# A change to a kernel

A Trainium2 kernel in raw Bass. Each change is traced through the code before it is run; then its result is given, and at the end why.

## The inputs

From the reference program:

~~~python
kernel_name = 'mk_sandwich_d1_jaxref_r8_cf1b76'
~~~

The reference program's inputs, by name, type and shape:

~~~text
L0_attn_x: float32 [16, 256, 256]
L0_attn_W_Q: float32 [16, 256, 128]
L0_attn_W_K: float32 [16, 256, 128]
L0_attn_W_V: float32 [16, 256, 128]
L0_attn_W_O: float32 [16, 128, 256]
L0_attn_b_Q: float32 [16, 128]
L0_attn_b_K: float32 [16, 128]
L0_attn_b_V: float32 [16, 128]
L0_attn_b_O: float32 [256]
L0_ffn_gate_W_packed: int32 [2048, 128]
L0_ffn_gate_scales: float32 [2048, 8]
L0_ffn_up_W_packed: int32 [2048, 128]
L0_ffn_up_scales: float32 [2048, 8]
L0_ffn_down_W_packed: int32 [256, 1024]
L0_ffn_down_scales: float32 [256, 64]
~~~

## The kernel

This version passes the check below. Parts that the changes do not touch are left out, as marked.

~~~python
import concourse.bass as bass
from concourse import mybir
from contextlib import ExitStack
F32 = mybir.dt.float32
F32R = mybir.dt.float32r
I32 = mybir.dt.int32
F16 = mybir.dt.float16
ALU = mybir.AluOpType
ACT = mybir.ActivationFunctionType
P = 128
D = 256
KT = D // P
HEADS = 16
E = 128
SEQ = 256
CHUNK = 512
TT = CHUNK // P
TOKENS = 16 * SEQ
NCH = TOKENS // CHUNK
HG = 4
EPS = 1e-5
MASKED = -100000.0 * float(E) ** 0.5
SCALE = float(E) ** -0.5
MLP = 2048
# ... lines 25 to 31 stand in the diff
    return (a, h), (b, h if a == "q" else h + 1)
PAIRS = [both("q", "k", 0), both("q", "k", 1), both("v", "v", 0), both("v", "v", 2),
         both("q", "k", 2), both("q", "k", 3)]
for h in range(0, HEADS - HG, HG):
    PAIRS += [both("o", "o", h), both("q", "k", h + 4), both("q", "k", h + 5), both("o", "o", h + 2),
              both("v", "v", h + 4), both("v", "v", h + 6), both("q", "k", h + 6),
# ... lines 38 to 50 stand in the diff
    def add(self, ins, by=1):
        ins.then_inc(self.sem, by)
        self.value += by
        return self.value
def split_count(kind, h):
    return 1 + [(kind, h) in pair for pair in PAIRS].index(True)
STEPS_ALL = NCH * HEADS
# ... lines 58 to 82 stand in the diff
    return kind == "v" and m % 2 == 1
def full_key(n, kind, m):
    if kind == "xT":
# ... lines 86 to 89 left out
def full_places():
    place = {("xT", 0, 0): 0, ("xT", 0, 1): 1, ("q", 0): 2, ("k", 0): 3}
    gates, late, at = {}, [], len(place)
    for n, kind, m in STEPS:
        if kind == "gu" and m < 2:
            gates[m] = at
# ... lines 96 to 102 stand in the diff
            place[key] = at
            at += 1
    return place, gates, late
PLACE, GATES, LATE = full_places()
# ... lines 107 to 109 left out
def bank_of(key):
    return PLACE[key] % FB
def nth(key):
    return ORDER[PLACE[key]] + 1
def split(key):
    return SPLITS[PLACE[key]] + 1
def copied(key):
    return COPIES[PLACE[key]] + 1
class Memory:
    def __init__(self, nc, ctx):
        def sb(name, shape, dt=F32):
            return ctx.enter_context(nc.sbuf_tensor(name, shape, dt))
        self.ident = sb("ident", [P, P])
        self.power = sb("power", [P, TT])
        self.mask = sb("mask", [P, SEQ])
# ... lines 125 to 128 left out
        self.wv_p = [big[:, s, qk_size:].rearrange("p (h k e) -> p h k e", k=KT, e=E)
                     for s in range(2)]
        self.w4_all = [big[:, s, :].rearrange("p (n r e) -> p n r e", r=2, e=P) for s in range(2)]
        self.wo_p = [sb(f"wo_{s}", [P, HEADS, D], F32R) for s in ("hi", "lo")]
        self.raw = sb("w_raw", [P, RAW, 2, D])
        self.bias_q = sb("bias_q", [P, HEADS])
        self.bias_k = sb("bias_k", [P, HEADS])
        self.bias_v = sb("bias_v", [P, HEADS])
        self.bias_o = sb("bias_o", [P, D])
        self.x_in = sb("x_in", [P, TT, D])
# ... lines 139 to 159 stand in the diff
        self.w4 = sb("w4", [P, 2, P])
        self.w4_hi = sb("w4_hi", [P, 2, P], F32R)
        self.stats = sb("stats", [P, TT, 6])
        self.mv = sb("mv", [P, TT, 2])
        self.var_eps = sb("var_eps", [P, TT])
        self.rstd = sb("rstd", [P, TT])
# ... lines 166 to 181 stand in the diff
            return [p[:, h].rearrange("p m k e -> p m (k e)") for p in self.wqk_p]
        if kind == "v":
            return [p[:, h:h + 2].rearrange("p h k e -> p h (k e)") for p in self.wv_p]
        return [p[:, h:h + 2] for p in self.wo_p]
class Signals:
    def __init__(self, nc, ctx):
        def sem(name):
            return ctx.enter_context(nc.semaphore(name))
        self.w = [sem(f"w_loaded{i}") for i in range(RAW)]
        self.w_hi = sem("w_hi")
        self.w_split = sem("w_split")
# ... lines 193 to 198 stand in the diff
        self.w4_stored = sem("w4_stored")
        self.w4_all = [sem(f"w4_loaded{q}") for q in range(NT // 2)]
# ... lines 201 to 207 left out
        self.full = sem("full_ready")
        self.hi = sem("full_hi")
        self.lo = sem("full_lo")
        self.late = sem("v_late_copied")
        self.scores = sem("scores_ready")
        self.masked = sem("masked_ready")
# ... lines 214 to 222 stand in the diff
        self.out_used = sem("out_evacuated")
        self.dve = sem("dve_chain")
        self.pool = sem("pool_chain")
        self.xT = sem("x1nT_ready")
# ... lines 227 to 229 left out
        self.up = sem("up_ready")
        self.sq = sem("square_ready")
        self.arg = sem("tanh_argument_ready")
        self.tanh = sem("tanh_ready")
        self.inter = sem("inter_ready")
# ... lines 235 to 245 left out
def y_norm(c):
    return 2 * NCH + 2 * c + (1 if c < NCH else 0)
def y_next_norm(c):
    return 2 * NCH + 2 * c + 2
# ... lines 250 to 265 stand in the diff
        last = (6 * q + 5) // 2
        sp.wait_ge(s.full, nth(("k", (NCH - 1) * HEADS + min(last, HEADS - 1))))
        if last >= HEADS:
            sp.wait_ge(s.full, nth(("v", STEPS_ALL // HG - 1, TT - 1)))
        sp.wait_ge(s.w4_stored, 32 * (6 * q + 6))
        for part in range(2):
# ... lines 272 to 277 left out
    def next_x(c, src):
        sp.wait_ge(s.xn, c + 1)
        sp.dma_start(mem.x_in[:], src).then_inc(s.x, 16)
    def finish(c):
# ... lines 282 to 303 stand in the diff
        if n == 1:
            bq, bk, bv, bo = biases
            for dst, src in ((mem.bias_q, bq), (mem.bias_k, bk), (mem.bias_v, bv)):
# ... lines 307 to 312 left out
    for n in range(STEPS_ALL):
        c, j = n // HEADS, n % HEADS
# ... lines 315 to 328 stand in the diff
                    load_w4(q)
    def finish_y(c):
        sp.wait_ge(s.y, c + 1)
        dst = chunk(out_v, c - 1) if c else chunk(x1_v, NCH - 1)
        sp.dma_start(dst, mem.stream[:]).then_inc(s.y_stored, 16)
        if c < NCH:
            sp.dma_start(mem.x_res[:], chunk(x1_v, c)).then_inc(s.yres, 16)
    sp.wait_ge(s.stored, 16 * (NCH - 1))
    for c in range(NCH):
        if c == NCH - 2:
            sp.wait_ge(s.y_stored, 16)
        if c < NCH - 1:
# ... lines 341 to 344 left out
            sp.dma_start(mem.x_in[:], chunk(x1_v, c + 1)).then_inc(s.x, 16)
        if c == NCH - 1:
            sp.wait_ge(s.y_stored, 16)
# ... lines 348 to 382 stand in the diff
                       scale=GELU_C * GELU_A).then_inc(s.tanh, 1)
    def inter_hi(n, j):
        act.wait_ge(s.inter, n + 1)
        act.activation(mem.iT[j % 4][0], mem.act_v[j % 2], ACT.Copy).then_inc(s.iT_hi, 1)
    def weights_hi(n):
        act.wait_ge(s.w[n % RAW], 16 * (n // RAW + 1))
        act.activation(mem.parts_of(PAIRS[n])[0], mem.raw[:, n % RAW], ACT.Copy).then_inc(s.w_hi, 1)
    weights_hi(0)
    for kt in range(KT):
# ... lines 392 to 414 stand in the diff
                full(count, mem.v[0][:, m // 2, :], bank).then_inc(s.hi, 1)
            elif kind == "z":
                full(count, mem.zT[0][:], bank, mem.bias_v[:, h:h + 1]).then_inc(s.hi, 1)
# ... lines 418 to 437 stand in the diff
        elif kind == "gu":
# ... lines 439 to 444 left out
    for c, j, kind, m in MLP_STEPS:
# ... lines 446 to 463 left out
def tensor_program(nc, pe, mem, s):
    def three(out, a, b, start, stop, skip=False):
        nc.tensor.matmul(out, a[0], b[0], start=start, stop=False, skip_group_check=skip)
        nc.tensor.matmul(out, a[0], b[1], start=False, stop=False, skip_group_check=skip)
        return nc.tensor.matmul(out, a[1], b[0], start=False, stop=stop, skip_group_check=skip)
    def bank_free(place):
        before = place - FB
        if before in COPIES:
# ... lines 472 to 474 left out
    def project(bank, h, which):
        for kt in range(KT):
            last = three(bank[:], [p[:, h, which, kt, :] for p in mem.wqk_p],
                         [p[:, kt, :] for p in mem.xnT], kt == 0, kt == KT - 1)
        last.then_inc(s.full, 1)
    def transpose_x(src, kt, bank):
        for t in range(TT):
# ... lines 482 to 504 stand in the diff
    pe.wait_ge(s.xn, 1)
    for kt in range(KT):
        transpose_x(mem.stream, kt, mem.fbank[bank_of(("xT", 0, kt))]).then_inc(s.full, 1)
    pe.wait_ge(s.lo, KT)
    pe.wait_ge(s.w_split, split_count("k", 0))
    for m, kind in enumerate("qk"):
        key = (kind, 0)
# ... lines 512 to 516 left out
    for n, kind, m in STEPS:
        c, j, h = n // HEADS, n % HEADS, m % HEADS
        if kind in FULLS:
            key = full_key(n, kind, m)
            bank = mem.fbank[bank_of(key)]
            bank_free(PLACE[key])
        if kind in ("q", "k"):
# ... lines 524 to 528 left out
        elif kind == "xT":
            if m == 0:
# ... lines 531 to 542 stand in the diff
            pe.wait_ge(s.lo, split(("k", m)))
# ... lines 544 to 548 left out
        elif kind == "z":
            if m % HG == 0:
# ... lines 551 to 563 stand in the diff
            pe.wait_ge(s.lo, split(("z", m)))
            if h == 0 and m:
                pe.wait_ge(s.out_used, m // HEADS)
# ... lines 567 to 575 left out
        elif kind == "gu":
            if m == 0:
# ... lines 578 to 586 stand in the diff
        if kind == "xT":
            pe.wait_ge(s.inter, c * NT + NT - 3)
            pe.wait_ge(s.xn, NCH + 2 + c)
# ... lines 590 to 604 stand in the diff
            if m == 0:
                pe.wait_ge(s.out_used, NCH)
# ... lines 607 to 616 left out
def vector_program(dve, mem, s):
    chain = Tally(s.dve)
    xn, x_in, x_res = mem.stream, mem.x_in, mem.x_res
    def after(ins):
        chain.add(ins)
        dve.wait_ge(s.dve, chain.value)
    def full(n, dst, hi, bank, bias=None):
        dve.wait_ge(s.hi, n)
        if bias is None:
            ins = dve.tensor_tensor(dst, bank, hi.bitcast(F32), ALU.subtract)
# ... lines 627 to 646 stand in the diff
        after(last)
# ... lines 648 to 656 left out
    def finish_x1(part, c):
        if part in (0, 1):
            stats_of(xn, 2 * part)
        elif part == 2:
            moments()
        elif part in (3, 4):
            dve.wait_ge(s.rstd, x1_norm(c))
            after(standardise(xn, xn, 2 * (part - 3)))
        else:
            t = 2 * (part - 5)
            dve.wait_ge(s.xres, c * 16)
            dve.tensor_tensor(xn[:, t:t + 2, :], xn[:, t:t + 2, :], x_res[:, t:t + 2, :],
                              ALU.add).then_inc(s.res_used, 1)
    def norm_next_x(part, c):
        if part in (0, 1):
            dve.wait_ge(s.x, c * 16 + 32)
            stats_of(x_in, 2 * part)
        elif part == 2:
            moments()
        else:
            dve.wait_ge(s.rstd, next_norm(c))
            if c:
                dve.wait_ge(s.stored, c * 16)
# ... lines 680 to 731 stand in the diff
        stats_of(x_in, t)
# ... lines 733 to 735 left out
        last = standardise(xn, x_in, t)
    last.then_inc(s.xn, 1)
    for kt in range(KT):
# ... lines 739 to 795 stand in the diff
            for i in range(2):
# ... lines 797 to 802 left out
    def finish_y(part, c):
        if part in (0, 1):
            if c:
                dve.wait_ge(s.down_used, c)
            stats_of(y, 2 * part)
            if part == 1:
                moments()
        elif part in (2, 3):
            dve.wait_ge(s.rstd, y_norm(c))
            after(standardise(y, y, 2 * (part - 2)))
        else:
            t = 2 * (part - 4)
            if c:
                dve.wait_ge(s.yres, c * 16)
            else:
                dve.wait_ge(s.xres, NCH * 16)
            last = dve.tensor_tensor(y[:, t:t + 2, :], y[:, t:t + 2, :], x_res[:, t:t + 2, :],
                                     ALU.add)
            if part == 5:
                last.then_inc(s.y, 1)
    def norm_next_y(part, c):
        if part in (0, 1):
# ... lines 825 to 828 left out
        elif part in (2, 3):
# ... lines 830 to 833 left out
    def between(c, j):
        if j < 6:
            finish_y(j, c)
        elif 7 <= j < 11 and c < NCH - 1:
            norm_next_y(j - 7, c)
    for c, j, kind, m in MLP_STEPS:
        n = c * NT + m
        if kind == "xT":
            for kt in range(KT):
                dve.wait_ge(s.xT_hi, c * KT + kt + 1)
                dve.tensor_tensor(mem.xnT[1][:, kt, :], (mem.gbank, mem.hbank)[kt][0][:],
                                  mem.xnT[0][:, kt, :].bitcast(F32),
                                  ALU.subtract).then_inc(s.xT_lo, 1)
        elif kind == "gu":
            argument(n, m)
# ... lines 849 to 857 stand in the diff
    pool.memset(mem.ident[:], 0.0).then_inc(s.pool, 1)
    pool.memset(mem.mask[:], 0.0).then_inc(s.pool, 1)
# ... lines 860 to 867 left out
    chain = Tally(s.pool, 2)
    def roots(count):
        pool.wait_ge(s.var, count)
# ... lines 871 to 887 stand in the diff
        pool.tensor_tensor(lo, mem.raw[:, n % RAW], hi.bitcast(F32),
                           ALU.subtract).then_inc(s.w_split, 1)
# ... lines 890 to 892 left out
    def inter_lo(n, j):
        pool.wait_ge(s.iT_hi, n + 1)
        hi, lo = mem.iT[j % 4]
        pool.tensor_tensor(lo, mem.act_v[j % 2], hi.bitcast(F32),
                           ALU.subtract).then_inc(s.iT_lo, 1)
# ... lines 898 to 928 stand in the diff
    inter_lo(NCH * NT - 1, NT - 1)
    roots(y_norm(NCH))
def block_kernel(nc, x, w_pairs, bq, bk, bv, bo, words, scales, out):
    x_v = x.rearrange("b (t p) d -> p (b t) d", p=P)
    out_v = out.rearrange("b (t p) d -> p (b t) d", p=P)
    x1 = nc.dram_tensor("x1_scratch", (TOKENS, D), F32, kind="Internal").ap()
# ... lines 935 to 950 stand in the diff
        @block.vector
        def _(dve):
            vector_program(dve, mem, s)
        @block.gpsimd
        def _(pool):
            pool_program(pool, mem, s)
def kernel(**inputs):
# ... lines 958 to 964 left out
    for kind in "qkv":
# ... lines 966 to 969 left out
    def columns(kind):
        gate, up = (given[f"ffn_{m}_{kind}"].reshape(q, P, 2, -1).transpose(3, 0, 2, 1)
                    for m in ("gate", "up"))
        down = given[f"ffn_down_{kind}"].reshape(2, P, q, -1).transpose(3, 2, 0, 1)
        gate_up = _np.stack([gate, up], axis=3).reshape(gate.shape[0], q, 4, P)
# ... lines 975 to 993 left out
~~~

## The check

Each version is built for the chip and then run in the instruction-level simulator with its race detector on. The run must end, and the outputs must be finite and agree with the reference within bounds. A version can fail by a data race, a semaphore race, a deadlock, NaN or inf, wrong values, a read of memory that it has not written, or a refusal by the build. The simulator fills memory that was never written with NaN and refuses most reads of bytes that still belong to an earlier tile. The race detector takes semaphore waits and drains, with what follows from them, as order. Queue order serves between TensorE's matmuls and transposes, except in the row-tile case below; on another engine it does not order a compute instruction's write after an earlier compute instruction's read, whatever the distance. It also counts as data races, when nothing orders them, two engines on one PSUM bank and 32-partition quadrant, reads included; two matmuls from different row tiles of one tiling mode into one bank and quadrant; and two Pool instructions in which different Q7 cores both read or both write the same 16 partitions, the cores being counted from each operand's start partition. A wait on an engine's compute instruction covers its earlier compute instructions. Most reads of SBUF or PSUM bytes last written under another tensor's name are refused, padding included.

## Change 1, to the kernel above

~~~diff
--- before.py
+++ after.py
@@ -25,7 +25,6 @@
 NT = MLP // P
 BLK = 32
 PIECES = 3 * NT
-PPS = PIECES // NCH
 GELU_C = 0.7978845608028654
 GELU_A = 0.044715
 def both(a, b, h):
@@ -38,13 +37,19 @@
               both("q", "k", h + 7)]
 PAIRS += [both("o", "o", HEADS - HG), both("o", "o", HEADS - 2)]
 FIRST_PAIRS = 4
+def piece_of_step(n):
+    c, j = n // HEADS, n % HEADS
+    if c and j in W4_SLOTS:
+        piece = (c - 1) * len(W4_SLOTS) + W4_SLOTS.index(j)
+        return piece if piece < PIECES else None
+    return None
 def pairs_of_step(n):
     first = FIRST_PAIRS + 2 * n
     return range(first, min(first + 2, len(PAIRS)))
 RAW = 2
 FB, UB = 3, 3
-W4_SLOTS = [1, 3, 5, 7, 9, 11]
-X1_ROOTS, NEXT_ROOTS = 5, 11
+W4_SLOTS = [1, 3, 5, 7, 9, 11, 13]
+X1_ROOTS, NEXT_ROOTS = 6, 13
 class Tally:
     def __init__(self, sem, value=0):
         self.sem, self.value = sem, value
@@ -58,25 +63,31 @@
 def step_plan(n):
     last = STEPS_ALL - 1
     if n == last:
-        return [("gu", 0), ("T", n), ("pT", n - 1), ("out", n - 2), ("z", n - 1), ("gu", 1)]
+        return [("gu", 0), ("T", n), ("out", n - 3), ("z", n - 2), ("pT", n - 1), ("gu", 1)]
     if n == last + 1:
-        return [("out", n - 2), ("pT", n - 1), ("z", n - 1), ("gu", 2), ("out", n - 1)]
-    plan = [("q", n + 1), ("T", n), ("k", n + 1)]
+        return [("out", n - 3), ("z", n - 2), ("pT", n - 1), ("gu", 2), ("out", n - 2),
+                ("z", n - 1), ("gu", 3), ("out", n - 1)]
+    plan = [("q", n + 1), ("k", n + 1), ("T", n)]
+    if n % HEADS == HEADS - 2:
+        plan += [("xT", 0)]
+    if n > 2:
+        plan += [("out", n - 3)]
+    if n % HEADS == HEADS - 2:
+        plan += [("xT", 1)]
+    if n > 1:
+        plan += [("z", n - 2)]
     if n > 0:
         plan += [("pT", n - 1)]
-    if n % HEADS == HEADS - 2:
-        plan += [("xT", 0)]
-    if n > 1:
-        plan += [("out", n - 2)]
-    if n % HEADS == HEADS - 2:
-        plan += [("xT", 1)]
-    plan += [("scores", n + 1)]
-    if n > 0:
-        plan += [("z", n - 1)]
-    if n % HG == 0:
-        plan += [("v", t) for t in range(TT)]
-    return plan
+    values = [("v", t) for t in range(TT)] if n % HG == 1 else []
+    return plan + (values + [("scores", n + 1)] if n == 1 else [("scores", n + 1)] + values)
 STEPS = [(n, kind, m) for n in range(STEPS_ALL + 1) for kind, m in step_plan(n)]
+def vector_steps():
+    for n in range(STEPS_ALL + 1):
+        plan = step_plan(n)
+        if n > 1 and ("scores", n + 1) in plan:
+            plan.remove(("z", n - 2))
+            plan.insert(plan.index(("scores", n + 1)) + 1, ("z", n - 2))
+        yield from ((n, kind, m) for kind, m in plan)
 FULLS = ("q", "k", "v", "z", "xT")
 LAST_Z = ("z", STEPS_ALL - 1)
 def whole(kind, m):
@@ -96,7 +107,7 @@
             at += 1
         elif kind in FULLS:
             key = full_key(n, kind, m)
-            if key == LAST_Z:
+            if kind == "z" and n == STEPS_ALL:
                 at = place["z", m - 1] + FB
             if whole(kind, m):
                 late.append(at)
@@ -139,21 +150,21 @@
         self.x_res = sb("x_res", [P, TT, D])
         self.stream = sb("stream", [P, TT, D])
         self.xnT = [sb(f"xnT_{s}", [P, KT, CHUNK], F32R) for s in ("hi", "lo")]
-        self.q_both = [sb(f"qT{i}", [P, 2, CHUNK], F32R) for i in range(2)]
-        self.k_both = [sb(f"kT{i}", [P, 2, CHUNK], F32R) for i in range(2)]
-        self.qT = [[q[:, s, :] for s in range(2)] for q in self.q_both]
-        self.kT = [[k[:, s, :] for s in range(2)] for k in self.k_both]
+        self.qT = [[sb(f"qT{i}_{s}", [P, 2, P], F32R) for s in ("hi", "lo")] for i in range(2)]
+        self.kT = [[sb(f"kT{i}_{s}", [P, CHUNK], F32R) for s in ("hi", "lo")] for i in range(2)]
+        self.q_early = [sb(f"q_early{i}", [P, 2, P]) for i in range(2)]
+        self.k_early = [sb(f"k_early{i}", [P, 2, P]) for i in range(2)]
         self.v = [sb(f"v_{s}", [P, TT // 2, HG * E], F32R) for s in ("hi", "lo")]
         self.v_late = sb("v_late", [P, TT // 2, HG * E])
         rows = sb("probs", [P, 2 * CHUNK])
         self.probs = [rows[:, b * 384:(b + 1) * 384] for b in range(2)]
-        self.pT = [[sb(f"pT{b}_{s}", [P, SEQ], F32R) for s in ("hi", "lo")] for b in range(2)]
-        self.turned = [sb(f"turned{b}", [P, 4, 3, 32]) for b in range(2)]
-        self.back = [[sb(f"back{i}{b}", [P, 4, 3, 32]) for b in range(2)] for i in range(2)]
+        self.pT = [sb(f"pT_{s}", [P, 2, 2, P], F32R) for s in ("hi", "lo")]
+        self.turned = sb("turned", [P, 4, 3, 2, 32])
+        self.back = [sb(f"back{i}", [P, 4, 3, 2, 32]) for i in range(2)]
         self.zT = [sb(f"zT_{s}", [P, CHUNK], F32R) for s in ("hi", "lo")]
         self.nmax = [[sb(f"nmax{i}{b}", [P, 2]) for b in range(2)] for i in range(2)]
-        self.sums = [[sb(f"sums{i}{b}", [P, 2]) for b in range(2)] for i in range(2)]
-        self.rsum = [[sb(f"rsum{i}{b}", [P, 2]) for b in range(2)] for i in range(2)]
+        self.sums = [sb(f"sums{i}", [P, 4]) for i in range(2)]
+        self.rsum = [sb(f"rsum{i}", [P, 4]) for i in range(2)]
         self.words = sb("words", [P, P], I32)
         self.spread = sb("spread", [P, P], I32)
         self.scale = sb("scale", [P, P])
@@ -166,16 +177,15 @@
         raw = self.raw[:].rearrange("p a b d -> p (a b d)")
         self.th = [raw[:, i * CHUNK:(i + 1) * CHUNK] for i in range(2)]
         self.act_v = [rows[:, i * CHUNK:(i + 1) * CHUNK] for i in range(2)]
-        self.iT = [*self.qT, *self.kT]
+        self.iT = [*([p[:] for p in k] for k in self.kT), *([p[:, i, :] for p in self.v]
+                                                            for i in range(2))]
         def bank(name, shape):
             return ctx.enter_context(nc.psum_tensor(name, shape, F32))
         self.fbank = [bank(f"fbank{i}", [P, 512]) for i in range(FB)]
         self.ubank = [bank(f"ubank{i}", [P, 512]) for i in range(UB)]
         self.obank = [bank(f"obank{i}", [P, 2, D]) for i in range(2)]
-        units = 2 * STEPS_ALL
-        self.gbank = [*(self.fbank[GATES[i] % FB] for i in range(2)), self.ubank[(units - 1) % UB]]
-        self.hbank = [*(self.ubank[(units - 3 + i) % UB] for i in range(2)),
-                      self.fbank[bank_of(LAST_Z)]]
+        self.gbank = [*(self.fbank[GATES[i] % FB] for i in range(2)), self.fbank[bank_of(LAST_Z)]]
+        self.hbank = [self.ubank[(2 * STEPS_ALL - UB + i) % UB] for i in range(3)]
     def parts_of(self, pair):
         (kind, h), _ = pair
         if kind == "q":
@@ -193,6 +203,7 @@
         self.bias = sem("bias_loaded")
         self.const = sem("const_ready")
         self.words = sem("words_loaded")
+        self.spread = sem("words_spread")
         self.w4 = sem("w4_dequantised")
         self.w4_hi = sem("w4_hi")
         self.w4_lo = sem("w4_lo")
@@ -214,9 +225,9 @@
         self.exp = sem("exp_ready")
         self.rsum = sem("sums_inverted")
         self.probs = sem("probs_ready")
-        self.turned = [sem(f"probs{b}_turned") for b in range(2)]
-        self.sent = [sem(f"turned{b}_stored") for b in range(2)]
-        self.back = [sem(f"turned{b}_back") for b in range(2)]
+        self.turned = sem("probs_turned")
+        self.sent = sem("turned_stored")
+        self.back = sem("turned_back")
         self.pT_hi = sem("pT_hi")
         self.pT_lo = sem("pT_lo")
         self.out = sem("out_ready")
@@ -250,16 +261,23 @@
 def mlp_plan(c, j):
     ahead = [("gu", j + 2)] if c < NCH - 1 or j + 2 < NT else []
     if c == 0 and j < 2:
-        ahead = [("gu", 3)] if j == 0 else []
+        ahead = []
     if j == NT - 3:
         return ahead + ([("xT", 0)] if c < NCH - 1 else []) + [("down", j)]
     if j == NT - 2:
         return [("down", j)] + ahead
     return ahead + [("down", j)]
 MLP_STEPS = [(c, j, kind, m) for c in range(NCH) for j in range(NT) for kind, m in mlp_plan(c, j)]
-def slot(m):
-    return 1 if m % NT == NT - 1 else m % NT % 3
-def load_program(sp, mem, s, x_v, w_pairs, biases, w4_v, x1_v, turned_v, out_v):
+def slot(n):
+    c, m = n // NT, n % NT
+    if c == 0 and m < 4:
+        return m % 2
+    if c == 0:
+        return (m - 2) % 3 if m < NT - 2 else m - NT + 3
+    return 1 if m == NT - 1 else m % 3
+def before_in_slot(n):
+    return next((i for i in range(n - 1, -1, -1) if slot(i) == slot(n)), None)
+def load_program(sp, mem, s, x_v, w_pairs, biases, words_v, scales_v, w4_v, x1_v, turned_v, out_v):
     def chunk(view, c):
         return view[:, c * TT:(c + 1) * TT, :]
     def load_w4(q):
@@ -282,22 +300,29 @@
         sp.wait_ge(s.res_used, c * 2)
         sp.dma_start(chunk(x1_v, c - 1), mem.stream[:]).then_inc(s.stored, 16)
         sp.dma_start(mem.x_res[:], chunk(x_v, c)).then_inc(s.xres, 16)
+    def w4_load(n):
+        if n:
+            sp.wait_ge(s.w4, n)
+        sp.dma_start(mem.words[:], words_v[:, n * P:(n + 1) * P]).then_inc(s.words, 16)
+        sp.dma_start(mem.scale[:], scales_v[:, n * P:(n + 1) * P].unsqueeze(1).broadcast_to(
+            [P // 16, 16, P])).then_inc(s.words, 16)
+    def w4_store(n):
+        sp.wait_ge(s.w4_lo, n + 1)
+        for part, src in enumerate((mem.w4_hi[:].bitcast(F32), mem.w4[:])):
+            sp.dma_start(w4_v[part][:, n:n + 1], src.unsqueeze(1)).then_inc(s.w4_stored, 16)
     def send_around(n):
         i = n % 2
-        for b in range(2):
-            if n >= 2:
-                sp.wait_ge(s.back[b], 64 * (n - 1))
-            sp.wait_ge(s.turned[b], n + 1)
-            sp.dma_start(turned_v[i][b].rearrange("a i k c -> (a i) k c"),
-                         mem.turned[b][:].rearrange("p k u j -> p k (u j)")).then_inc(s.sent[b], 16)
+        sp.wait_ge(s.turned, n + 1)
+        if n >= 2:
+            sp.wait_ge(s.back, 64 * (n - 1))
+        sp.dma_start(turned_v[i].rearrange("a i k c -> (a i) k c"),
+                     mem.turned[:].rearrange("p k u b j -> p k (u b j)")).then_inc(s.sent, 16)
         if n >= 2:
             sp.wait_ge(s.full, nth(("z", n - 2)))
-        for b in range(2):
-            sp.wait_ge(s.sent[b], 16 * (n + 1))
-            for k in range(4):
-                sp.dma_start(mem.back[i][b][32 * k:32 * k + 32].rearrange("p a u j -> p a (u j)"),
-                             turned_v[i][b][:, :, k].rearrange("a i c -> i a c")
-                             ).then_inc(s.back[b], 16)
+        sp.wait_ge(s.sent, 16 * (n + 1))
+        for k in range(4):
+            sp.dma_start(mem.back[i][32 * k:32 * k + 32].rearrange("p a u b j -> p a (u b j)"),
+                         turned_v[i][:, :, k].rearrange("a i c -> i a c")).then_inc(s.back, 16)
     sp.dma_start(mem.x_in[:], chunk(x_v, 0)).then_inc(s.x, 16)
     for n in range(FIRST_PAIRS):
         load_pair(n)
@@ -315,14 +340,19 @@
         send_around(n)
         for pair in pairs_of_step(n + 1):
             load_pair(pair)
-        if c and j == 8:
+        if n == HEADS - 1:
+            w4_load(0)
+        done = piece_of_step(n - 1) if n else None
+        if done is not None:
+            w4_store(done)
+            if done + 1 < PIECES:
+                w4_load(done + 1)
+        if c and j == 10:
             finish(c)
             if c == 1:
                 sp.wait_ge(s.stored, 16)
-        if j == 12 and 0 < c + 1 < NCH - 1:
-            next_x(c + 1, chunk(x_v, c + 2))
-        elif j == 12 and c + 1 == NCH - 1:
-            next_x(c + 1, chunk(x1_v, 0))
+        if j == 14 and 0 < c + 1 < NCH:
+            next_x(c + 1, chunk(x_v, c + 2) if c + 1 < NCH - 1 else chunk(x1_v, 0))
         if c == NCH - 1:
             for q in range(NT // 2):
                 if j == min((6 * q + 5) // 2, HEADS - 2) + 1:
@@ -348,35 +378,37 @@
         finish_y(c)
     finish_y(NCH)
     sp.wait_ge(s.y_stored, 16 + NCH * 16)
-def scalar_program(act, mem, s, words_v, scales_v, w4_v):
+def scalar_program(act, mem, s):
     def full(n, dst, bank, bias=None):
         act.wait_ge(s.full, n)
         if bias is None:
             return act.activation(dst, bank, ACT.Copy)
         return act.activation(dst, bank, ACT.Identity, bias=bias)
+    def queries(n, i, bank, bias):
+        by_half = bank.rearrange("p (b r e) -> p b r e", r=2, e=P)
+        full(n, mem.qT[i][0][:], by_half[:, :, 1, :], bias)
+        act.activation(mem.q_early[i][:], by_half[:, :, 0, :], ACT.Identity,
+                       bias=bias).then_inc(s.hi, 1)
+    def keys(n, i, bank, bias):
+        by_half = bank.rearrange("p (b r e) -> p b r e", r=2, e=P)
+        full(n, mem.kT[i][0][:], bank, bias)
+        act.activation(mem.k_early[i][:], by_half[:, :, 0, :], ACT.Identity,
+                       bias=bias).then_inc(s.hi, 1)
     def exps(u, i, b):
         act.wait_ge(s.masked, u + 1)
-        pr, nmax, sums = mem.probs[b], mem.nmax[i][b], mem.sums[i][b]
+        pr, nmax, sums = mem.probs[b], mem.nmax[i][b], mem.sums[i][:, 2 * b:2 * b + 2]
         act.activation(pr[:, 0:P], pr[:, 0:P], ACT.Exp, bias=nmax[:, 0:1],
                        scale=-1.0, accum_out=sums[:, 0:1])
         act.activation(pr[:, P:384], pr[:, P:384], ACT.Exp, bias=nmax[:, 1:2],
                        scale=-1.0, accum_out=sums[:, 1:2]).then_inc(s.exp, 1)
-    def w4_load(n):
-        act.dma_start(mem.words[:], words_v[:, n * P:(n + 1) * P]).then_inc(s.words, 16)
-        act.dma_start(mem.scale[:], scales_v[:, n * P:(n + 1) * P].unsqueeze(1).broadcast_to(
-            [P // 16, 16, P])).then_inc(s.words, 16)
     def w4_hi(n):
         act.wait_ge(s.w4, n + 1)
+        if n:
+            act.wait_ge(s.w4_stored, n * 32)
         act.activation(mem.w4_hi[:], mem.w4[:], ACT.Copy).then_inc(s.w4_hi, 1)
-        if n + 1 < PIECES:
-            w4_load(n + 1)
-    def w4_store(n):
-        act.wait_ge(s.w4_lo, n + 1)
-        for part, src in enumerate((mem.w4_hi[:].bitcast(F32), mem.w4[:])):
-            act.dma_start(w4_v[part][:, n:n + 1], src.unsqueeze(1)).then_inc(s.w4_stored, 16)
     def square(n, j):
         act.wait_ge(s.gate, n + 1)
-        act.activation(mem.th[j % 2], mem.gbank[slot(j)][:], ACT.Square).then_inc(s.sq, 1)
+        act.activation(mem.th[j % 2], mem.gbank[slot(n)][:], ACT.Square).then_inc(s.sq, 1)
     def tanh(n, j):
         act.wait_ge(s.arg, n + 1)
         act.activation(mem.th[j % 2], mem.th[j % 2], ACT.Tanh,
@@ -392,23 +424,26 @@
         key = ("xT", 0, kt)
         full(nth(key), mem.xnT[0][:, kt, :], mem.fbank[bank_of(key)][:]).then_inc(s.hi, 1)
     act.wait_ge(s.bias, 64)
-    for kind, dst, bias in (("q", mem.qT, mem.bias_q), ("k", mem.kT, mem.bias_k)):
-        key = (kind, 0)
-        full(nth(key), dst[0][0], mem.fbank[bank_of(key)][:], bias[:, 0:1]).then_inc(s.hi, 1)
+    for kind, part, bias in (("q", queries, mem.bias_q), ("k", keys, mem.bias_k)):
+        part(nth((kind, 0)), 0, mem.fbank[bank_of((kind, 0))][:], bias[:, 0:1])
     for n in range(1, FIRST_PAIRS):
         weights_hi(n)
     for b in range(2):
         exps(b, 0, b)
-    w4_load(0)
     for n, kind, m in STEPS:
         c, j, h = n // HEADS, n % HEADS, m % HEADS
         if kind in FULLS:
             key = full_key(n, kind, m)
             count, bank = nth(key), mem.fbank[bank_of(key)][:]
             if kind == "q":
-                full(count, mem.qT[h % 2][0], bank, mem.bias_q[:, h:h + 1]).then_inc(s.hi, 1)
+                queries(count, h % 2, bank, mem.bias_q[:, h:h + 1])
             elif kind == "k":
-                full(count, mem.kT[h % 2][0], bank, mem.bias_k[:, h:h + 1]).then_inc(s.hi, 1)
+                keys(count, h % 2, bank, mem.bias_k[:, h:h + 1])
+                for pair in pairs_of_step(n):
+                    weights_hi(pair)
+                done = piece_of_step(n - 1) if n else None
+                if done is not None:
+                    w4_hi(done)
             elif whole(kind, m):
                 full(count, mem.v_late[:, m // 2, :], bank).then_inc(s.late, 1)
             elif kind == "v":
@@ -418,20 +453,10 @@
             else:
                 full(count, mem.xnT[0][:, m, :], bank).then_inc(s.hi, 1)
         elif kind == "pT":
-            for b in range(2):
-                act.wait_ge(s.back[b], 64 * (m + 1))
-                act.activation(mem.pT[b][0][:].rearrange("p (u a j) -> p u a j", a=4, j=32),
-                               mem.back[m % 2][b][:, :, 0:2, :].rearrange("p a u j -> p u a j"),
-                               ACT.Copy).then_inc(s.pT_hi, 1)
-            for pair in pairs_of_step(n):
-                weights_hi(pair)
-            if j - 2 in W4_SLOTS:
-                w4_store(c * PPS + W4_SLOTS.index(j - 2))
-            if j - 1 in W4_SLOTS:
-                w4_hi(c * PPS + W4_SLOTS.index(j - 1))
-        elif kind == "T" and n == 0:
-            for pair in pairs_of_step(n):
-                weights_hi(pair)
+            act.wait_ge(s.back, 64 * (m + 1))
+            act.activation(mem.pT[0][:].rearrange("p u b (a j) -> p (u b) a j", j=32),
+                           mem.back[m % 2][:, :, 0:2].rearrange("p a u b j -> p (u b) a j"),
+                           ACT.Copy).then_inc(s.pT_hi, 1)
         elif kind == "scores":
             for b in range(2):
                 exps(2 * m + b, h % 2, b)
@@ -482,23 +507,19 @@
             last = nc.tensor.transpose(bank[:, t * P:(t + 1) * P], src[:, t, kt:D:KT], mem.ident[:])
         return last
     def scores(u, i, b):
-        bank, q, k, k_both = mem.ubank[u % UB], mem.qT[i], mem.kT[i], mem.k_both[i]
-        o = b * SEQ
-        nc.tensor.matmul(bank[:].rearrange("p (r e) -> p r e", e=P)[:, 0:4:3, :],
-                         q[0][:, o:o + P], k_both[:, :, o:o + P],
-                         start=True, stop=False, skip_group_check=True)
-        nc.tensor.matmul(bank[:, 0:P], q[1][:, o:o + P], k[0][:, o:o + P],
-                         start=False, stop=True, skip_group_check=True)
-        three(bank[:, P:384], [p[:, o + P:o + SEQ] for p in q],
-              [p[:, o:o + SEQ] for p in k], True, True).then_inc(s.scores, 1)
-    def gate_up(m):
-        if m < NT and m % 2 == 0:
-            pe.wait_ge(s.w4_all[(m % NT) // 2], 32)
-        i = m % NT
+        bank, o = mem.ubank[u % UB], b * SEQ
+        nc.tensor.matmul(bank[:, 0:P], mem.q_early[i][:, b, :], mem.k_early[i][:, b, :],
+                         start=True, stop=True)
+        three(bank[:, P:384], [p[:, b, :] for p in mem.qT[i]],
+              [p[:, o:o + SEQ] for p in mem.kT[i]], True, True).then_inc(s.scores, 1)
+    def gate_up(n):
+        i = n % NT
+        if n < NT and i % 2 == 0:
+            pe.wait_ge(s.w4_all[i // 2], 32)
         for up, banks in ((0, mem.gbank), (1, mem.hbank)):
             for kt in range(KT):
-                n = 6 * (i // 2) + 2 * (i % 2) + up
-                last = three(banks[slot(m)][:], [p[:, n, kt, :] for p in mem.w4_all],
+                piece = 6 * (i // 2) + 2 * (i % 2) + up
+                last = three(banks[slot(n)][:], [p[:, piece, kt, :] for p in mem.w4_all],
                              [p[:, kt, :] for p in mem.xnT], kt == 0, kt == KT - 1)
             last.then_inc(s.up if up else s.gate, 1)
     pe.wait_ge(s.const, 3)
@@ -531,12 +552,13 @@
                 pe.wait_ge(s.xn, c + 2)
             transpose_x(mem.stream, m, bank).then_inc(s.full, 1)
         elif kind == "v":
+            first = j // HG * HG
             if m == 0 and c == 0:
-                pe.wait_ge(s.w_split, split_count("v", j + HG - 1))
+                pe.wait_ge(s.w_split, split_count("v", first + HG - 1))
             for kt in range(KT):
                 last = three(bank[:].rearrange("p (h e) -> p h e", h=HG),
                              [p[:, kt, m * P:(m + 1) * P] for p in mem.xnT],
-                             [p[:, j:j + HG, kt, :] for p in mem.wv_p],
+                             [p[:, first:first + HG, kt, :] for p in mem.wv_p],
                              kt == 0, kt == KT - 1)
             last.then_inc(s.full, 1)
         elif kind == "scores":
@@ -551,13 +573,14 @@
                 pe.wait_ge(s.lo, split(("v", m // HG, TT - 2)))
                 pe.wait_ge(s.late, copied(("v", m // HG, TT - 1)))
             e0 = (m % HG) * E
+            pe.wait_ge(s.pT_lo, m + 1)
             for b in range(2):
-                pe.wait_ge(s.pT_lo, 2 * m + b + 1)
                 o = b * SEQ
-                three(bank[:, o:o + SEQ], [p[:, b, e0:e0 + E] for p in mem.v],
-                      [p[:] for p in mem.pT[b]], True, False)
+                three(bank[:, o:o + SEQ].rearrange("p (u e) -> p u e", e=P),
+                      [p[:, b, e0:e0 + E] for p in mem.v], [p[:, :, b, :] for p in mem.pT],
+                      True, False)
                 last = nc.tensor.matmul(bank[:, o + P:o + SEQ].rearrange("p (a j) -> p a j", j=32),
-                                        mem.v_late[:, b, e0:e0 + E], mem.back[m % 2][b][:, :, 2, :],
+                                        mem.v_late[:, b, e0:e0 + E], mem.back[m % 2][:, :, 2, b, :],
                                         start=False, stop=True)
             last.then_inc(s.full, 1)
         elif kind == "out":
@@ -578,9 +601,9 @@
                 pe.wait_ge(s.lo, split(("xT", NCH, KT - 1)))
             if m < 2:
                 bank_free(GATES[m])
+                pe.wait_ge(s.masked, 2 * STEPS_ALL - 2 + m)
             else:
-                pe.wait_ge(s.lo, split(LAST_Z))
-            pe.wait_ge(s.masked, 2 * STEPS_ALL - 2 + m)
+                pe.wait_ge(s.inter, before_in_slot(m) + 1)
             gate_up(m)
     for c, j, kind, m in MLP_STEPS:
         n = c * NT + m
@@ -590,15 +613,15 @@
             for kt in range(KT):
                 transpose_x(mem.x_in, kt, (mem.gbank, mem.hbank)[kt][0]).then_inc(s.xT, 1)
         elif kind == "gu":
-            if m == NT:
+            ahead = c * NT + m
+            if ahead == 4:
+                pe.wait_ge(s.lo, split(LAST_Z))
+                pe.wait_ge(s.masked, 2 * STEPS_ALL)
+            elif m == NT:
                 pe.wait_ge(s.xT_lo, c * KT + KT)
-            elif m == NT + 1:
-                pe.wait_ge(s.inter, c * NT + NT)
-            elif m == NT - 1:
-                pe.wait_ge(s.inter, c * NT + NT - 2)
-            elif m >= 3:
-                pe.wait_ge(s.inter, c * NT + m - 2)
-            gate_up(m if c == 0 else m + NT)
+            else:
+                pe.wait_ge(s.inter, before_in_slot(ahead) + 1)
+            gate_up(ahead)
         else:
             pe.wait_ge(s.iT_hi, n + 1)
             pe.wait_ge(s.iT_lo, n + 1)
@@ -627,20 +650,20 @@
         else:
             ins = dve.scalar_tensor_tensor(dst, bank, bias, hi.bitcast(F32), ALU.add, ALU.subtract)
         ins.then_inc(s.lo, 1)
+    def queries(n, i, bank, bias):
+        full(n, mem.qT[i][1][:], mem.qT[i][0][:],
+             bank.rearrange("p (b r e) -> p b r e", r=2, e=P)[:, :, 1, :], bias)
     def mask_scores(u, i, b):
         bank, pr, nmax = mem.ubank[u % UB], mem.probs[b], mem.nmax[i][b]
         dve.wait_ge(s.scores, u + 1)
-        chain.add(dve.tensor_tensor(pr[:, 0:P], bank[:, 384:512], mem.mask[:, P:SEQ], ALU.add))
-        for lo, hi, part, added in ((P, 384, 1, mem.mask[:]), (0, P, 0, pr[:, 0:P])):
-            if part == 0:
-                dve.wait_ge(s.dve, chain.value)
+        for lo, hi, part, mask in ((0, P, 0, mem.mask[:, P:SEQ]), (P, 384, 1, mem.mask[:])):
             last = dve.tensor_tensor_reduce(
-                out=pr[:, lo:hi], in0=bank[:, lo:hi], in1=added, scale=-SCALE, scalar=3.0e38,
+                out=pr[:, lo:hi], in0=bank[:, lo:hi], in1=mask, scale=-SCALE, scalar=3.0e38,
                 op0=ALU.add, op1=ALU.min, accum_out=nmax[:, part:part + 1])
         last.then_inc(s.masked, 1)
-    def invert_sums(u, i, b):
-        dve.wait_ge(s.exp, u + 1)
-        dve.reciprocal(mem.rsum[i][b][:], mem.sums[i][b][:]).then_inc(s.rsum, 1)
+    def invert_sums(n, i):
+        dve.wait_ge(s.exp, 2 * n + 2)
+        dve.reciprocal(mem.rsum[i][:], mem.sums[i][:]).then_inc(s.rsum, 1)
     def stats_of(src, t):
         for i in (t, t + 1):
             last = dve.bn_stats(mem.stats[:, i, :], src[:, i, :])
@@ -680,52 +703,41 @@
             last = standardise(xn, x_in, 2 * (part - 3))
             if part == 4:
                 last.then_inc(s.xn, 1)
-    def spread0(n):
+    def spread(n):
         dve.wait_ge(s.words, n * 32 + 32)
+        if n:
+            dve.wait_ge(s.w4, n)
         after(dve.tensor_scalar(mem.spread[:], mem.words[:], 0xF0, 12, ALU.bitwise_and,
                                 ALU.logical_shift_left))
         after(dve.scalar_tensor_tensor(mem.spread[:], mem.words[:], 0xF, mem.spread[:],
                                        ALU.bitwise_and, ALU.bitwise_or))
-    def spread1():
         dve.tensor_scalar(mem.words[:], mem.spread[:], 0x80008, 12, ALU.bitwise_and,
                           ALU.logical_shift_left)
         after(dve.tensor_scalar(mem.spread[:], mem.spread[:], 0x70007, 9, ALU.bitwise_and,
                                 ALU.logical_shift_left))
-        after(dve.tensor_tensor(mem.spread[:], mem.spread[:], mem.words[:], ALU.bitwise_or))
-    def scaled(n):
-        if n:
-            dve.wait_ge(s.w4_stored, n * 32)
-        pair = mem.spread[:].bitcast(F16).rearrange("p (w r) -> p r w", r=2)
-        for r in range(2):
-            last = dve.scalar_tensor_tensor(mem.w4[:, r, :], pair[:, r, :], 16384.0,
-                                            mem.scale[:], ALU.mult, ALU.mult)
-        last.then_inc(s.w4, 1)
-    X1_AT = {(2, "sum"): 0, (4, "sum"): 1, (4, "z"): 2, (6, "masked"): 3, (6, "sum"): 4,
-             (7, "sum"): 5, (8, "z"): 6}
-    NEXT_AT = {(8, "sum"): 0, (10, "sum"): 1, (10, "z"): 2, (12, "masked"): 3, (12, "sum"): 4}
+        dve.tensor_tensor(mem.spread[:], mem.spread[:], mem.words[:],
+                          ALU.bitwise_or).then_inc(s.spread, 1)
+    X1_AT = {(5, "end"): (0, 1, 2), (9, "end"): (3, 4, 5, 6)}
+    NEXT_AT = {(10, "sum"): (0,), (12, "sum"): (1, 2), (13, "end"): (3, 4)}
     def extra(c, j, place):
-        if c and (j, place) in X1_AT:
-            finish_x1(X1_AT[j, place], c)
-        if (j, place) in NEXT_AT:
-            norm_next_x(NEXT_AT[j, place], c)
-        if j in W4_SLOTS:
-            if place == "masked":
-                spread0(c * PPS + W4_SLOTS.index(j))
-            elif place == "sum":
-                spread1()
-            else:
-                scaled(c * PPS + W4_SLOTS.index(j))
+        for part in X1_AT.get((j, place), ()) if c else ():
+            finish_x1(part, c)
+        for part in NEXT_AT.get((j, place), ()):
+            norm_next_x(part, c)
+        piece = piece_of_step(c * HEADS + j)
+        if piece is not None and place == ("end" if j % HG == 1 else "sum"):
+            spread(piece)
     def argument(n, j):
         dve.wait_ge(s.sq, n + 1)
         dve.scalar_tensor_tensor(mem.th[j % 2], mem.th[j % 2], 1.0 / GELU_A,
-                                 mem.gbank[slot(j)][:], ALU.add, ALU.mult).then_inc(s.arg, 1)
+                                 mem.gbank[slot(n)][:], ALU.add, ALU.mult).then_inc(s.arg, 1)
     def gated(n, j):
         dve.wait_ge(s.tanh, n + 1)
         act_v = mem.act_v[j % 2]
-        after(dve.scalar_tensor_tensor(act_v, mem.th[j % 2], 1.0, mem.gbank[slot(j)][:],
+        after(dve.scalar_tensor_tensor(act_v, mem.th[j % 2], 1.0, mem.gbank[slot(n)][:],
                                        ALU.add, ALU.mult))
         dve.wait_ge(s.up, n + 1)
-        dve.scalar_tensor_tensor(act_v, act_v, 0.5, mem.hbank[slot(j)][:],
+        dve.scalar_tensor_tensor(act_v, act_v, 0.5, mem.hbank[slot(n)][:],
                                  ALU.mult, ALU.mult).then_inc(s.inter, 1)
     dve.wait_ge(s.x, 16)
     for t in (0, 2):
@@ -739,57 +751,56 @@
         key = ("xT", 0, kt)
         full(split(key), mem.xnT[1][:, kt, :], mem.xnT[0][:, kt, :], mem.fbank[bank_of(key)][:])
     dve.wait_ge(s.bias, 64)
-    for kind, dst, bias in (("q", mem.qT, mem.bias_q), ("k", mem.kT, mem.bias_k)):
-        key = (kind, 0)
-        full(split(key), dst[0][1], dst[0][0], mem.fbank[bank_of(key)][:], bias[:, 0:1])
+    queries(split(("q", 0)), 0, mem.fbank[bank_of(("q", 0))][:], mem.bias_q[:, 0:1])
+    full(split(("k", 0)), mem.kT[0][1][:], mem.kT[0][0][:], mem.fbank[bank_of(("k", 0))][:],
+         mem.bias_k[:, 0:1])
     dve.wait_ge(s.const, 3)
     for b in range(2):
         mask_scores(b, 0, b)
-    for b in range(2):
-        invert_sums(b, 0, b)
-    for n, kind, m in STEPS:
+    invert_sums(0, 0)
+    for n, kind, m in vector_steps():
         c, j, h = n // HEADS, n % HEADS, m % HEADS
         if kind in FULLS:
             key = full_key(n, kind, m)
             if whole(kind, m):
+                if m == TT - 1:
+                    extra(c, j, "end")
                 continue
             count, bank = split(key), mem.fbank[bank_of(key)][:]
             if kind == "q":
-                full(count, mem.qT[h % 2][1], mem.qT[h % 2][0], bank, mem.bias_q[:, h:h + 1])
+                queries(count, h % 2, bank, mem.bias_q[:, h:h + 1])
             elif kind == "k":
-                full(count, mem.kT[h % 2][1], mem.kT[h % 2][0], bank, mem.bias_k[:, h:h + 1])
+                full(count, mem.kT[h % 2][1][:], mem.kT[h % 2][0][:], bank, mem.bias_k[:, h:h + 1])
             elif kind == "v":
                 full(count, mem.v[1][:, m // 2, :], mem.v[0][:, m // 2, :], bank)
             elif kind == "z":
                 full(count, mem.zT[1][:], mem.zT[0][:], bank, mem.bias_v[:, h:h + 1])
-                extra(c, j, "z")
+                if n < STEPS_ALL - 1:
+                    invert_sums(n + 1, (n + 1) % 2)
+                    extra(c, j, "sum")
             else:
                 full(count, mem.xnT[1][:, m, :], mem.xnT[0][:, m, :], bank)
         elif kind == "T":
             for b in range(2):
                 dve.wait_ge(s.probs, 2 * m + b + 1)
-                if m:
-                    dve.wait_ge(s.sent[b], 16 * m)
-                dve.transpose(mem.turned[b][:].rearrange("p k u j -> p u k j"),
-                              mem.probs[b].rearrange("p (u k j) -> p u k j", u=3, k=4)
-                              ).then_inc(s.turned[b], 1)
+                if m and b == 0:
+                    dve.wait_ge(s.sent, 16 * m)
+                last = dve.transpose(mem.turned[:, :, :, b, :].rearrange("p k u j -> p u k j"),
+                                     mem.probs[b].rearrange("p (u k j) -> p u k j", u=3, k=4))
+            last.then_inc(s.turned, 1)
         elif kind == "scores":
             for b in range(2):
                 mask_scores(2 * m + b, h % 2, b)
-            extra(c, j, "masked")
-            for b in range(2):
-                invert_sums(2 * m + b, h % 2, b)
-                if b == 0:
-                    extra(c, j, "sum")
+            if n < 2:
+                invert_sums(m, h % 2)
         elif kind == "gu":
             argument(m, m)
             if m:
                 if m > 1:
                     dve.wait_ge(s.iT_lo, m - 1)
                 gated(m, m)
-        elif kind == "out" and m == STEPS_ALL - 3:
-            for b in range(2):
-                dve.wait_ge(s.turned[b], STEPS_ALL)
+        elif kind == "out" and m == STEPS_ALL - 4:
+            dve.wait_ge(s.turned, STEPS_ALL)
             gated(0, 0)
         elif kind == "out" and h == HEADS - 1:
             dve.wait_ge(s.out, m // HEADS + 1)
@@ -849,9 +860,11 @@
             if n >= 2:
                 dve.wait_ge(s.iT_lo, n - 1)
             gated(n, m)
-            if n == 3:
-                between(c, 0)
-            between(c, m - 2 if c == 0 and j == 0 else j)
+            if c == 0 and m < 9:
+                for part in ((0, 1) if m == 4 else (m - 3,)):
+                    finish_y(part, c)
+            else:
+                between(c, j)
     for part in range(6):
         finish_y(part, NCH)
 def pool_program(pool, mem, s):
@@ -871,17 +884,28 @@
         chain.add(pool.tensor_scalar(mem.var_eps[:], mem.mv[:, :, 1], EPS, 1.0, ALU.add, ALU.mult))
         pool.wait_ge(s.pool, chain.value)
         pool.tensor_tensor(mem.rstd[:], mem.var_eps[:], mem.power[:], ALU.pow).then_inc(s.rstd, 1)
+    def scaled(n):
+        pool.wait_ge(s.spread, n + 1)
+        if n:
+            pool.wait_ge(s.w4_stored, n * 32)
+        pair = mem.spread[:].bitcast(F16).rearrange("p (w r) -> p r w", r=2)
+        for r in range(2):
+            last = pool.scalar_tensor_tensor(mem.w4[:, r, :], pair[:, r, :], 16384.0,
+                                             mem.scale[:], ALU.mult, ALU.mult)
+        last.then_inc(s.w4, 1)
     def w4_lo(n):
         pool.wait_ge(s.w4_hi, n + 1)
         pool.tensor_tensor(mem.w4[:], mem.w4[:], mem.w4_hi[:].bitcast(F32),
                            ALU.subtract).then_inc(s.w4_lo, 1)
-    def normalise(u, i, b):
-        pool.wait_ge(s.rsum, u + 1)
-        pr = mem.probs[b]
-        for lo, hi, part in ((0, P, 0), (P, 384, 1)):
-            last = pool.tensor_scalar(pr[:, lo:hi], pr[:, lo:hi], mem.rsum[i][b][:, part:part + 1],
-                                      1.0, ALU.mult, ALU.mult)
-        last.then_inc(s.probs, 1)
+    def normalise(n, i):
+        pool.wait_ge(s.rsum, n + 1)
+        for b in range(2):
+            pr = mem.probs[b]
+            for lo, hi, part in ((0, P, 0), (P, 384, 1)):
+                at = 2 * b + part
+                last = pool.tensor_scalar(pr[:, lo:hi], pr[:, lo:hi], mem.rsum[i][:, at:at + 1],
+                                          1.0, ALU.mult, ALU.mult)
+            last.then_inc(s.probs, 1)
     def weights_lo(n):
         pool.wait_ge(s.w_hi, n + 1)
         hi, lo = mem.parts_of(PAIRS[n])
@@ -898,31 +922,30 @@
     for n, kind, m in STEPS:
         c, j = n // HEADS, n % HEADS
         if kind == "T":
-            for b in range(2):
-                normalise(2 * m + b, m % 2, b)
-        if kind == "pT":
-            for b in range(2):
-                pool.wait_ge(s.pT_hi, 2 * m + b + 1)
-                hi, lo = mem.pT[b]
-                pool.tensor_tensor(lo[:].rearrange("p (u a j) -> p u a j", a=4, j=32),
-                                   mem.back[m % 2][b][:, :, 0:2, :].rearrange("p a u j -> p u a j"),
-                                   hi[:].bitcast(F32).rearrange("p (u a j) -> p u a j", a=4, j=32),
-                                   ALU.subtract).then_inc(s.pT_lo, 1)
-            if j - 1 in W4_SLOTS:
-                w4_lo(c * PPS + W4_SLOTS.index(j - 1))
+            normalise(m, m % 2)
+            for pair in pairs_of_step(n):
+                weights_lo(pair)
+            piece = piece_of_step(n - 1) if n else None
+            if piece is not None:
+                scaled(piece)
+                w4_lo(piece)
             if c and j == X1_ROOTS:
                 roots(x1_norm(c))
             if j == NEXT_ROOTS:
                 roots(next_norm(c))
-        if kind == "pT" or kind == "T" and n == 0:
-            for pair in pairs_of_step(n):
-                weights_lo(pair)
-        if kind == "gu" and m:
+        elif kind == "pT":
+            pool.wait_ge(s.pT_hi, m + 1)
+            hi, lo = mem.pT
+            pool.tensor_tensor(lo[:].rearrange("p u b (a j) -> p (u b) a j", j=32),
+                               mem.back[m % 2][:, :, 0:2].rearrange("p a u b j -> p (u b) a j"),
+                               hi[:].bitcast(F32).rearrange("p u b (a j) -> p (u b) a j", j=32),
+                               ALU.subtract).then_inc(s.pT_lo, 1)
+        elif kind == "gu" and m:
             inter_lo(m - 1, m - 1)
     for c, j, kind, m in MLP_STEPS:
         if kind == "gu":
             inter_lo(c * NT + m - 1, m - 1)
-            if j == (0 if c == 0 else 1):
+            if j == (2 if c == 0 else 1):
                 roots(y_norm(c))
             elif j == 8 and c < NCH - 1:
                 roots(y_next_norm(c))
@@ -935,16 +958,17 @@
     x1_v = x1.rearrange("(t p) d -> p t d", p=P)
     w4_v = [nc.dram_tensor(f"w4_{s}_scratch", (P, PIECES, 2, P), F32, kind="Internal").ap()
             for s in ("hi", "lo")]
-    turned_v = nc.dram_tensor("turned_scratch", (2, 2, 4, 32, 4, 96), F32, kind="Internal").ap()
+    turned_v = nc.dram_tensor("turned_scratch", (2, 4, 32, 4, 192), F32, kind="Internal").ap()
     with ExitStack() as ctx:
         mem, s = Memory(nc, ctx), Signals(nc, ctx)
         block = ctx.enter_context(nc.Block())
         @block.sync
         def _(sp):
-            load_program(sp, mem, s, x_v, w_pairs, (bq, bk, bv, bo), w4_v, x1_v, turned_v, out_v)
+            load_program(sp, mem, s, x_v, w_pairs, (bq, bk, bv, bo), words, scales, w4_v, x1_v,
+                         turned_v, out_v)
         @block.scalar
         def _(act):
-            scalar_program(act, mem, s, words, scales, w4_v)
+            scalar_program(act, mem, s)
         @block.tensor
         def _(pe):
             tensor_program(nc, pe, mem, s)
~~~

### Trace

1. The hunks in order.
 - Plan: `PPS` goes, `piece_of_step` comes, and `W4_SLOTS` has 7 entries. Roots move to j=6 and j=13. `step_plan` becomes q, k, T, out(n-3), z(n-2), pT(n-1), scores, with v at n%4==1. `vector_steps` moves z behind scores. The last z's take a common bank.
 - Memory: `qT` keeps late queries only. `q_early` and `k_early` are fp32. `pT`, `turned`, `back`, `sums` and `rsum` merge both batches. `iT` aliases `kT` and `v`. gbank and hbank are remapped.
 - Signals: `spread` is new; `turned`, `sent` and `back` become single semaphores.
 - MLP: new `slot` and `before_in_slot`; gu3 moves to step 128.
 - SP takes the w4 loads and stores. ACT gets `queries` and `keys`. PE runs an fp32 early score. DVE masks directly from the bank and inverts sums once per step. Pool runs `scaled`.
 - DRAM: `turned_v` becomes (2,4,32,4,192).

2. Pieces. PIECES=48 and slots give 7*7=49 places, so piece 0 falls at step 17 and piece 47 at c=7, j=11, stored at j=12. `load_w4(7)` at j=15 waits for `w4_stored` 1536 = 32*48, which is reached. Words: `w4_load(0)` is issued at step 15 and DVE waits 32. `w4_load(n)` waits `s.w4 >= n`, which Pool raises after `s.spread`, so DVE's use of `words` and Pool's use of `scale` are both over.

3. `mem.w4`: `scaled(n)` waits `w4_stored` 32n, so both stores of the previous piece are over. ACT's `w4_hi` has the same wait. Pool's in-place subtraction follows `s.w4_hi`. `scaled` moves a scalar_tensor_tensor with an F16 input to Pool; all operands are in SBUF, which Pool can reach. The Trainium skill does not say whether Pool takes that form.

4. Value groups. v of group g is computed at step 4g+1, behind z(4g-1), and z(4g) comes at step 4g+2. ACT overwrites `mem.v` only after the v matmuls' `full`, which follows z(4g-1) on PE. xT at j=14 follows q(15), k(15) and the j=13 values, so `xnT` is free.

5. Full banks. A value step has places q,k,z,v0..v3. v2 waits for z's split, which DVE performs behind scores(n+1). Is that a cycle? PE issues scores(n+1) ahead of v except at n=1, and n=1 has no z. No cycle there.

6. Tail. With gate 0 at place a, z125 is a+1, gate 1 is a+2, and z126, z127 are a+4, a+7. The gates and the z's occupy three different banks. hbank gives units 253, 254, 255; gu0 waits masked 254, gu1 255, gu4 256. gu2 waits inter 1 and gu3 inter 2. m=14 takes slot 1 (before: 12), m=15 slot 2 (before: 13), n=17 slot 1 (before: 14). The xT transposes write slot 0, last used by m=11, and wait inter 13.

7. `iT[2]` is `v[:,0,:]`, and z127 is issued after gu2. Could `inter_hi(2)` overwrite v early? ACT's gu lines are left out. If it sits at gu3, as Pool's `inter_lo(m - 1)` does, ACT has already waited for z127's `full`. The printed lines show no fault.

8. Round trip. `pT` has one buffer. ACT processes z(n-2), waiting its `full`, before writing pT(n-1); Pool's low part waits `pT_hi`. `back[i]` is refilled after `nth(("z", n - 2))`. (u b) merges in both patterns: strides 256/128 in pT and 64/32 in back, leaving three free dims. 4*3*2*32 gives rows of 4*192, matching DRAM. `turned` is rewritten only after `dve.wait_ge(s.sent, 16 * m)`.

9. Norms. Parts 0-2 run at j=5, roots at 6, parts 3-6 at j=9 and the store at 10. Next-norm: moments at j=12, roots at 13, standardise at the end of 13 after `stored`. next_x at j=14 waits xn c+2, which has been raised. `x` reaches 144 by the last chunk. In order.

10. `probs[b]`. DVE's T(n) reads it: `dve.transpose(mem.turned[...], mem.probs[b]...)`. The next write is `mask_scores(2*(n+1)+b, ...)`, `out=pr[:, lo:hi]`, on the same engine. What orders this write after that read? DVE is a FIFO, but under the check queue order does not order a write after an earlier read on this engine. A wait chain is required.

11. In the old plan T(n) stood before k(n+1). PE's scores(n+1) waited `split(("k", m))`, an increment by a DVE instruction behind T(n), so `s.scores` carried T(n) back to DVE. In the new plan k(n+1) precedes T(n), and that increment covers nothing of T(n).

12. Other edges, first trip n=0. DVE runs q(1), k(1), T(0), then mask of unit 2. T(0) waits `probs` 1 and 2 and raises only `s.turned`, on b=1. `s.turned` is awaited by SP in `send_around(0)`; its data comes back for pT(0), in step 1. DVE next waits `s.scores >= 3`. PE gets there through q(1) and k(1) and the k split, all ahead of T(0). The left-out lines of the scores branch cannot hold a wait on an indexed `s.turned[b]`, since that is now a single semaphore, and unit 2 is below UB=3, so no bank reuse needs one. Nothing printed closes it.

13. Is n=0 an exception? At n=1 the values go before scores(2): v3 waits v0's split, which DVE does behind T(1), so that trip is closed. A middle trip n=6: PE waits z(3)'s split for the bank and for out(3), done by DVE in step 5; pT_lo for z(4); k(7)'s split, before T(6). T(6) is not covered. With z moved behind scores in `vector_steps`, no other DVE split stands between T(6) and the mask. At n=126 the xT splits follow T, but z124's bank waits for k's split, and scores(127) again has no edge. The gap recurs in most steps.

14. The tail does guard the same bytes: `dve.wait_ge(s.turned, STEPS_ALL)` stands before `gated(0, 0)` writes `act_v`, over `probs`. The mask writes have no such wait.

15. Weighing. The data would probably be right on silicon, but the relation is missing on every schedule and is first met at unit 2, before any later part. Pool's scalar_tensor_tensor is a smaller doubt at the build. Forecast: a data race on `probs`, DVE transpose read against DVE mask write.

Verdict before the run: it fails with a data race (chance of passing: 14 in 100).

### Result

The version was refused by the build.

~~~text
ValueError: I-20900: Engine Pool is invalid for TensorScalarPtr instruction. Must be DVE. A scalar_tensor_tensor runs only on the Vector engine (DVE), and the compiler refuses the program. Use nc.vector.scalar_tensor_tensor
  line 978, in block_kernel: @block.gpsimd
  line 980, in _: pool_program(pool, mem, s)
  line 930, in pool_program: scaled(piece)
  line 893, in scaled: last = pool.scalar_tensor_tensor(mem.w4[:, r, :], pair[:, r, :], 16384.0,
~~~

## Trying a fix

Error I-20900 refuses the Pool instruction at failing-version line 893: `pool.scalar_tensor_tensor` inside `scaled`, reached from `scaled(piece)` at line 930. The change moved this product from DVE to Pool, where the form does not build; step 3 had only doubted it. No other printed Pool line uses it. Pool must still form `pair * 16384.0 * mem.scale`, so one `tensor_scalar` writes the first product into `mem.w4`, a wait on the Pool chain covers it, and two `tensor_tensor` calls multiply by the scales. This keeps the product on Pool.

The refusal also hides the gap of steps 10 to 13: `T` reads `probs`, and the mask then writes them with no wait between. T(m-1) makes `s.turned` equal m, so the scores branch waits for m.

~~~diff
--- before.py
+++ after.py
@@ -790,4 +790,5 @@
             last.then_inc(s.turned, 1)
         elif kind == "scores":
+            dve.wait_ge(s.turned, m)
             for b in range(2):
                 mask_scores(2 * m + b, h % 2, b)
@@ -890,7 +891,8 @@
             pool.wait_ge(s.w4_stored, n * 32)
         pair = mem.spread[:].bitcast(F16).rearrange("p (w r) -> p r w", r=2)
+        chain.add(pool.tensor_scalar(mem.w4[:], pair, 16384.0, 1.0, ALU.mult, ALU.mult))
+        pool.wait_ge(s.pool, chain.value)
         for r in range(2):
-            last = pool.scalar_tensor_tensor(mem.w4[:, r, :], pair[:, r, :], 16384.0,
-                                             mem.scale[:], ALU.mult, ALU.mult)
+            last = pool.tensor_tensor(mem.w4[:, r, :], mem.w4[:, r, :], mem.scale[:], ALU.mult)
         last.then_inc(s.w4, 1)
     def w4_lo(n):
~~~

Both new Pool forms already occur in the kernel, and `s.w4` still rises once, after the last read of `spread` and `scale`. Multiplying by 16384 first is exact for these values, so the result keeps its rounding. T(m-1) always precedes the scores of m on DVE, so its wait cannot deadlock. The F16 input on Pool is new, and the large reordering has never run: another race or a fault in the tail may show. Passing is somewhat likelier than failing. Chance of passing: 62 in 100.

The patched version passed the check.

The run confirms that the refusal is gone and that both hunks together pass; the patched version was not run on a chip. The patch cures the fault for the check and keeps the product on Pool, at the price of an added Pool instruction and wait. The `s.turned` hunk was not tested alone, so the race is not proven. Its wait also holds the first batch's mask write until both transposes are done, although that write reuses only the bytes that the first transpose reads.

## Why change 1 failed

The deciding rule, that a scalar_tensor_tensor runs only on the Vector engine, comes from the build's message. Before the change these lines were protected because `scaled` stood in the Vector program and issued `dve.scalar_tensor_tensor`. The first refused call belongs to the `T` entry of step 18, where `piece_of_step(17)` is 0. The build stops there, so no schedule or race check is reached.

On a chip. The build refuses this version, so no program exists and nothing reaches a chip.

The trace in hindsight. Step 3 met the deciding line, checked the memory that the operands lie in and left the instruction's engine open; step 15 ranked this "a smaller doubt". The printed code gave a warning: every printed `scalar_tensor_tensor` before the change is issued on `dve`, while Pool's printed compute is `memset`, `tensor_scalar` and `tensor_tensor`. That is a strong hint, though not proof.

Step 13 errs in a detail: at step 6, z(4)'s bank was last held by v3 of step 5, not by z(3). z(3)'s split is needed for out(3). The conclusion there is unaffected.

The race on `probs` from steps 10 to 12 was never run, since the failing version was not built and the patched version already waits on `s.turned`. The finding stays likely: no printed wait orders the mask write after the transpose's read in most steps.

To carry over. When a change moves an instruction from the Vector engine to Pool, check that Pool takes that instruction form, beyond its operands being in SBUF. A form that Pool nowhere else uses in the kernel, such as `scalar_tensor_tensor`, deserves first rank because the build meets it before any race.
